# A change to a kernel

A Trainium2 kernel in Tile for eight cores. Each change is traced through the code before it is run; then its result is given, and at the end why.

## The inputs

From the reference program:

~~~python
kernel_name = 'mk_prb_d1_jaxref_r4_11a978'
~~~

The reference program's inputs, by name, type and shape, before any split over the cores:

~~~text
L0_attn_x: bfloat16 [1, 4096, 256]
L0_attn_wq: bfloat16 [256, 256]
L0_attn_wk: bfloat16 [256, 256]
L0_attn_wv: bfloat16 [256, 256]
L0_attn_wgq: bfloat16 [256, 128]
L0_attn_wgk: bfloat16 [256, 128]
L0_attn_wgv: bfloat16 [256, 128]
L0_attn_r_out_w: bfloat16 [128, 256]
L0_attn_gate_local_w: bfloat16 [16, 16]
L0_attn_gate_remote_w: bfloat16 [16, 16]
L0_attn_w_out: bfloat16 [256, 256]
L0_ffn_Wr: bfloat16 [8, 256]
L0_ffn_W1: bfloat16 [8, 1024, 256]
L0_ffn_W2: bfloat16 [8, 256, 1024]
L0_ffn_W3: bfloat16 [8, 1024, 256]
~~~

## The kernel

This version passes the check below. Lines that stand in the diff are not repeated here, as marked.

~~~python
# ... lines 1 to 3 stand in the diff
from concourse import mybir
G = [list(range(8))]
BF = mybir.dt.bfloat16
F32 = mybir.dt.float32
F16 = mybir.dt.float16
AF = mybir.ActivationFunctionType
OP = mybir.AluOpType
AX = mybir.AxisListType
C = 112
NE = 7
def input_shard_spec():
    s = ("core_a", "core_b", "hbm")
# ... lines 16 to 22 stand in the diff
    p = np.arange(128)[:, None]
    f = np.arange(128)[None, :]
    ident = (p == f).astype(np.float32)
    tri = (p <= f).astype(np.float32)
    ones = np.ones((128, 128), np.float32)
    poolm = np.zeros((128, 2), np.float32)
    poolm[:64, 0] = 1 / 64
    poolm[64:, 1] = 1 / 64
    i = np.arange(64)[None, :]
    band = ((p > i) & (p <= i + 64)).astype(np.float32)
    band2 = np.concatenate([band, band], 1)
    cb = np.concatenate([ident, tri, ones, band2, poolm], 1).astype(bf)
    tab = np.zeros((8, 128, 128 + 512), np.float32)
    t = np.arange(512)[None, :]
    for r in range(8):
        b0 = band2.copy()
        if r == 0:
# ... lines 40 to 121 stand in the diff
            for j in range(4):
                T.transpose(t[:, j * 128:(j + 1) * 128], xb[:, j, k * 128:(k + 1) * 128], ident)
            A.copy(xT[:, k, :], t[:])
        wrT = sb.tile([128, 2, 8], BF, name="wrT")
# ... lines 126 to 132 stand in the diff
        for j in range(4):
            for k in range(2):
                T.matmul(lg[:, j * 8:(j + 1) * 8], xT[:, k, j * 128:(j + 1) * 128], wrT[:, k, :], start=(k == 0), stop=(k == 1))
        swr = sb.tile([128, 8], F32, name="swr")
        V.tensor_copy(swr[:], lg[:, 32:40])
        l = sb.tile([128, 4, 8], F32, name="l")
# ... lines 139 to 145 stand in the diff
        oh = sb.tile([128, 4, 7], BF, name="oh")
        rev = cft[:, 9:37].rearrange("p (j e) -> p j e", j=4)
        V.tensor_reduce(mx[:], l[:, :, 1:8], AX.X, OP.max)
        V.tensor_tensor(w_[:], l[:, :, 1:8], mx[:].unsqueeze(2).to_broadcast([128, 4, 7]), OP.is_equal)
# ... lines 150 to 170 stand in the diff
        g0 = sb.tile([128, 4], F32, name="g0")
        ge = sb.tile([128, 4], F32, name="ge")
        ma = sb.tile([128, 4], F32, name="ma")
# ... lines 174 to 324 stand in the diff
                T.matmul(sc[r][64 * eo:64 * eo + 64, :], GKT[32 * r:32 * r + 32, :], GQ[32 * r:32 * r + 32, eo, :], start=True, stop=True)
        pls = []
        for r in range(4):
            pe = sb.tile([128, 512], BF, name=f"pel{r}")
# ... lines 329 to 334 stand in the diff
            t = ps((128, 272))
            for jj in range(2):
                j = jp * 2 + jj
                for r in range(4):
                    T.matmul(t[:, jj * 136 + r * 34:jj * 136 + (r + 1) * 34], pls[r][:, j * 128:(j + 1) * 128],
                             GVx[:, r, :, :].rearrange("p e d -> p (e d)"), start=True, stop=True)
            tv = t[:].rearrange("p (j h d) -> p j h d", j=2, d=17)
            ls = rlsum[:, 2 * jp:2 * jp + 2, :]
            V.tensor_copy(ls, tv[:, :, :, 16])
            rl = wk.tile([128, 2, 8], F32, name="rl2")
            V.reciprocal(rl[:], ls)
# ... lines 346 to 402 stand in the diff
                T.matmul(a[:], wall[0][:, f, k * 128:(k + 1) * 128], own[:, k, :], start=(k == 0), stop=(k == 1))
            for k in range(2):
                T.matmul(b[:], wall[0][:, f, 256 + k * 128:384 + k * 128], own[:, k, :], start=(k == 0), stop=(k == 1))
# ... lines 406 to 422 stand in the diff
                a, b = ps((128, 4 * C)), ps((128, 4 * C))
                for i in range(4):
                    f = q * 4 + i
# ... lines 426 to 445 stand in the diff
            for i in range(2):
                cc.wait_inc(cc.sems[i], 16, acquire=[fin[i]])
        ov = out[0].rearrange("(r j p) d -> p r j d", r=8, p=128)
        for i in range(2):
            for jj in range(2):
                eng = nc.sync if jj == 0 else nc.scalar
                eng.dma_start(out=ov[:, :, 2 * i + jj, :], in_=fin[i][:, :, jj * 256:(jj + 1) * 256])
~~~

## The check

Each version is built for the chip and then run in the instruction-level simulator with its race detector on. The run must end, and the outputs must be finite and agree with the reference within bounds. A version can fail by a data race, a semaphore race, a deadlock, NaN or inf, wrong values, a read of memory that it has not written, or a refusal by the build. The simulator fills memory that was never written with NaN and refuses most reads of bytes that still belong to an earlier tile. Tile gives a tile its slot at its first write; tiles of one tag take their slots in the order in which the code first writes them, while other ready work may be reordered; a deadlock over slots is found when the kernel is built. The race detector takes semaphore waits and drains, with what follows from them, as order. Queue order serves between TensorE's matmuls and transposes, except in the row-tile case below; on another engine it does not order a compute instruction's write after an earlier compute instruction's read, whatever the distance. It also counts as data races, when nothing orders them, two engines on one PSUM bank and 32-partition quadrant, reads included; two matmuls from different row tiles of one tiling mode into one bank and quadrant; and two Pool instructions in which different Q7 cores both read or both write the same 16 partitions, the cores being counted from each operand's start partition. A wait on an engine's compute instruction covers its earlier compute instructions. Most reads of SBUF or PSUM bytes last written under another tensor's name are refused, padding included.

## Change 1, to the kernel above

~~~diff
--- before.py
+++ after.py
@@ -1,3 +1,4 @@
+from contextlib import ExitStack
 import numpy as np
 import ml_dtypes
 import concourse.bass as bass
@@ -16,7 +17,7 @@
     return {
         "L0_ffn_W1": (None, s, None),
         "L0_ffn_W3": (None, s, None),
-        "L0_ffn_W2": (None, None, s),
+        "L0_ffn_W2": (None, s, None),
     }
 def _consts():
     bf = ml_dtypes.bfloat16
@@ -40,82 +41,132 @@
             b0[:64] = 0
         tab[r, :, :128] = b0
         tab[r, :, 128:] = (p % 64) <= (r * 8 + t // 64)
-    ch = np.concatenate([np.broadcast_to(np.arange(C * NE)[None, :], (128, C * NE)), ident, ones], 1).astype(np.float16)
-    cf = np.zeros((128, 2 + NE + 28 + 1), np.float32)
+    cf = np.zeros((128, 46), np.float32)
     cf[:, 0] = 0.25 * ((np.arange(128) % 32) < 16)
     cf[:, 1] = 0.25 * ((np.arange(128) % 32) >= 16)
     cf[:, 2:2 + NE] = np.arange(128)[:, None] + C * np.arange(NE)[None, :]
     cf[:, 9:37] = np.tile(7 - np.arange(7), 4)[None, :]
     cf[:, 37] = -0.5
-    return cb, tab.astype(bf), ch, cf
+    cf[:, 38:46] = (np.arange(128)[:, None] // 16) == np.arange(8)[None, :]
+    return cb, tab.astype(bf), cf
 def kernel(tc, ins, outs):
     nc = tc.nc
     out = outs[0]
     V, A, P_, T = nc.vector, nc.scalar, nc.gpsimd, nc.tensor
     x = ins["L0_attn_x"][0]
-    cb, tab, ch, cf = _consts()
+    cb, tab, cf = _consts()
     cb_d = nc.inline_tensor(cb, name="cb_d")
     tab_d = nc.inline_tensor(tab, name="tab_d")
-    ch_d = nc.inline_tensor(ch, name="ch_d")
     cf_d = nc.inline_tensor(cf, name="cf_d")
     pid = nc.sync.partition_id()
     with tc.sbuf_pool(name="sb", bufs=1) as sb, tc.sbuf_pool(name="wk", bufs=2) as wk, \
             tc.psum_pool(name="ps", bufs=6) as pp, tc.psum_pool(name="pa", bufs=1) as pa:
         def ps(shape=(128, 512), dt=F32):
             return pp.tile(list(shape), dt, name="psb", tag="ps")
-        xb = sb.tile([128, 4, 256], BF, name="xb")
-        xh = sb.tile([64, 256], BF, name="xh")
-        nc.sync.dma_start(out=xb[:], in_=x[bass.ds(pid * 512, 512), :].rearrange("(j p) d -> p j d", p=128))
-        nc.sync.dma_start(out=xh[:], in_=x[bass.ds((pid * 512 + 4032) % 4096, 64), :])
         cbt = sb.tile([128, cb.shape[1]], BF, name="cbt")
         nc.scalar.dma_start(out=cbt[:], in_=cb_d[:, :])
         ident, tri, ones, band, poolm = cbt[:, 0:128], cbt[:, 128:256], cbt[:, 256:384], cbt[:, 384:512], cbt[:, 512:514]
         w13 = sb.tile([128, 2, 8, 256], BF, name="w13", tag="sA")
-        w1, w3 = w13[:, 0], w13[:, 1]
-        w2 = sb.tile([128, 8, 2, 128], BF, name="w2", tag="sB")
-        for s in (slice(0, 1), slice(1, 8)):
-            nc.sync.dma_start(out=w1[:, s], in_=ins["L0_ffn_W1"][s].rearrange("e f d -> f e d"))
-            nc.sync.dma_start(out=w3[:, s], in_=ins["L0_ffn_W3"][s].rearrange("e f d -> f e d"))
-            nc.sync.dma_start(out=w2[:, s], in_=ins["L0_ffn_W2"][s].rearrange("e (b p) f -> p e b f", p=128))
-        cft = sb.tile([128, cf.shape[1]], F32, name="cft")
-        nc.scalar.dma_start(out=cft[:], in_=cf_d[:, :])
-        wr = sb.tile([8, 256], BF, name="wr")
-        nc.scalar.dma_start(out=wr[:], in_=ins["L0_ffn_Wr"][:, :])
+        w2 = sb.tile([128, 2, 1024], BF, name="w2", tag="sB")
+        W1d, W3d = ins["L0_ffn_W1"], ins["L0_ffn_W3"]
+        W2d = ins["L0_ffn_W2"][:, :, :].rearrange("e d f -> (e d) f").rearrange("(g p) f -> p g f", p=128)
+        xb = sb.tile([128, 4, 256], BF, name="xb")
+        xh = sb.tile([64, 256], BF, name="xh")
         wts = {}
-        for nm in ("wq", "wk", "wv", "wgq", "wgk", "wgv", "w_out"):
+        def wload(eng, nm):
             d = ins["L0_attn_" + nm]
             t = sb.tile([128, 2, d.shape[1]], BF, name="t_" + nm)
-            nc.scalar.dma_start(out=t[:], in_=d[:, :].rearrange("(k p) n -> p k n", p=128))
+            eng.dma_start(out=t[:], in_=d[:, :].rearrange("(k p) n -> p k n", p=128))
             wts[nm] = t
-        rout = sb.tile([128, 256], BF, name="rout")
-        nc.gpsimd.dma_start(out=rout[:], in_=ins["L0_attn_r_out_w"][:, :])
-        gw = sb.tile([128, 2, 256], BF, name="gw")
-        for i, nm in enumerate(("gate_local_w", "gate_remote_w")):
-            nc.gpsimd.dma_start(out=gw[:, i, :], in_=ins["L0_attn_" + nm][:, :].rearrange("h d -> (h d)").unsqueeze(0).to_broadcast([128, 256]))
-        cht = sb.tile([128, ch.shape[1]], F16, name="cht")
-        nc.gpsimd.dma_start(out=cht[:], in_=ch_d[:, :])
-        io16, id16, on16 = cht[:, 0:C * NE], cht[:, C * NE:C * NE + 128], cht[:, C * NE + 128:C * NE + 256]
+        nc.scalar.dma_start(out=w13[:, 0, 0], in_=W1d[0])
+        nc.scalar.dma_start(out=w13[:, 1, 0], in_=W3d[0])
+        nc.sync.dma_start(out=xb[:], in_=x[bass.ds(pid * 512, 512), :].rearrange("(j p) d -> p j d", p=128))
+        nc.sync.dma_start(out=xh[:], in_=x[bass.ds((pid * 512 + 4032) % 4096, 64), :])
+        nc.sync.dma_start(out=w2[:, 0], in_=W2d[:, 0])
+        cft = sb.tile([128, cf.shape[1]], F32, name="cft")
+        nc.gpsimd.dma_start(out=cft[:], in_=cf_d[:, :])
+        wr = sb.tile([8, 256], BF, name="wr")
+        nc.gpsimd.dma_start(out=wr[:], in_=ins["L0_ffn_Wr"][:, :])
+        wload(nc.scalar, "wq")
+        wload(nc.scalar, "wk")
+        for s_ in (slice(1, 4), slice(4, 8)):
+            nc.sync.dma_start(out=w13[:, 0, s_], in_=W1d[s_].rearrange("e f d -> f e d"))
+            nc.sync.dma_start(out=w13[:, 1, s_], in_=W3d[s_].rearrange("e f d -> f e d"))
+            if s_.start == 1:
+                wload(nc.sync, "wv")
+                wload(nc.sync, "wgq")
+        nc.sync.dma_start(out=w2[:, 1], in_=W2d[:, 1])
+        gw = sb.tile([128, 2, 2], BF, name="gw")
+        with nc.allow_non_contiguous_dma(reason="tiny gate columns"):
+            for i, nm in enumerate(("gate_local_w", "gate_remote_w")):
+                nc.gpsimd.dma_start(out=gw[:, i, :], in_=ins["L0_attn_" + nm][:, :].rearrange("(k h) d -> (h d) k", k=2))
         tabt = sb.tile([128, 640], BF, name="tabt")
         nc.sync.dma_start(out=tabt[:], in_=tab_d[bass.ds(pid, 1), :, :].rearrange("o p f -> p (o f)"))
         lmask = tabt[:, 128:640]
+        for nm in ("wgk", "wgv", "w_out"):
+            wload(nc.sync, nm)
+        rout = sb.tile([128, 256], BF, name="rout")
+        nc.sync.dma_start(out=rout[:], in_=ins["L0_attn_r_out_w"][:, :])
         st = sb.tile([128, 5, 6], F32, name="st")
         mv = sb.tile([128, 5, 2], F32, name="mv")
         rs = sb.tile([128, 5], F32, name="rs")
         nh = sb.tile([128, 5], F32, name="nh")
         P_.memset(nh[:], -0.5)
-        P_.memset(mv[:], 0.0)
+        P_.memset(mv[:], 1.0)
+        P_.tensor_tensor(rs[:], mv[:, :, 1], nh[:], OP.pow)
+        mine = [sb.tile([128, 768], BF, name=f"mine{e}") for e in range(8)]
+        wall = [sb.tile([128, 8, 768], BF, name=f"wall{e}") for e in range(8)]
+        pl_mine = sb.tile([128, 2, 8], BF, name="pl_mine")
+        pl_all = sb.tile([128, 8, 16], BF, name="pl_all")
+        es = ExitStack()
+        cc = es.enter_context(tc.collective(replica_groups=G, shared_outs=[pl_all[:]] + [w[:] for w in wall], sems=9))
+        es.enter_context(tc.manual_schedule(engines={mybir.EngineType.PE, mybir.EngineType.Activation, mybir.EngineType.DVE}))
+        def w13T(e, evac):
+            t = ps((128, 512), BF)
+            for b in range(2):
+                T.transpose(t[:, b * 128:(b + 1) * 128], w13[:, 0, e, b * 128:(b + 1) * 128], ident)
+                T.transpose(t[:, 256 + b * 128:384 + b * 128], w13[:, 1, e, b * 128:(b + 1) * 128], ident)
+            evac(mine[e][:, 0:512], t[:])
+        def w2T(g, evac):
+            t = ps((128, 8, 4, 32), BF)
+            for f in range(8):
+                T.transpose(t[:, f].rearrange("p e d -> p (e d)"), w2[:, g, f * 128:(f + 1) * 128], ident)
+            for i in range(4):
+                evac(mine[g * 4 + i][:, 512:768].rearrange("p (f d) -> p f d", d=32), t[:, :, i, :])
+        def send(e):
+            cc.remote_dma_broadcast_einops(wall[e][:], mine[e][:], remote_sem=cc.sems[e], repeat="R p f -> S p R f")
+        def w2v(e, f):
+            return wall[e][:, :, 512 + f * 32:544 + f * 32]
+        w13T(0, A.copy)
+        V.bn_stats(st[:, 0, :], xb[:, 0, :])
+        V.bn_stats(st[:, 1, :], xb[:, 1, :])
+        w2T(0, A.copy)
+        send(0)
         for j in range(4):
-            V.bn_stats(st[:, j, :], xb[:, j, :])
+            if j >= 2:
+                V.bn_stats(st[:, j, :], xb[:, j, :])
             V.bn_aggr(mv[:, j, :], st[:, j, :])
         V.bn_stats(st[0:64, 4, :], xh[:])
         V.bn_aggr(mv[0:64, 4, :], st[0:64, 4, :])
-        P_.tensor_scalar(rs[:], mv[:, :, 1], 1e-5, None, OP.add)
+        V.tensor_scalar(rs[:], mv[:, :, 1], 1e-5, None, OP.add)
         P_.tensor_tensor(rs[:], rs[:], nh[:], OP.pow)
-        xn = sb.tile([128, 4, 256], BF, name="xn")
-        xnh = sb.tile([64, 256], BF, name="xnh")
-        for j in range(4):
-            V.tensor_scalar(xn[:, j, :], xb[:, j, :], mv[:, j, 0:1], rs[:, j:j + 1], OP.subtract, OP.mult)
-        V.tensor_scalar(xnh[:], xh[:], mv[0:64, 4, 0:1], rs[0:64, 4:5], OP.subtract, OP.mult)
+        io16 = sb.tile([128, C * NE], F16, name="io16")
+        P_.iota(io16[:], [[1, C * NE]], base=0, channel_multiplier=0, allow_small_or_imprecise_dtypes=True)
+        io16 = io16[:]
+        idon = sb.tile([128, 256], F16, name="idon")
+        P_.tensor_copy(idon[:, 0:128], ident)
+        P_.memset(idon[:, 128:256], 1.0)
+        id16, on16 = idon[:, 0:128], idon[:, 128:256]
+        Vx = sb.tile([128, 8, 16, 17], BF, name="Vx")
+        P_.memset(Vx[:, :, :, 16:17], 1.0)
+        mfull = sb.tile([128, 2, 4, 128], BF, name="mfull")
+        P_.tensor_copy(mfull[:, 0, 1:4, :], band.unsqueeze(1).to_broadcast([128, 3, 128]))
+        P_.tensor_copy(mfull[:, 1, :, :], band.unsqueeze(1).to_broadcast([128, 4, 128]))
+        P_.tensor_copy(mfull[:, 0, 0, :], tabt[:, 0:128])
+        GVx = sb.tile([128, 4, 2, 17], BF, name="GVx")
+        P_.memset(GVx[:], 0.0)
+        P_.memset(GVx[0:64, :, 0, 16:17], 1.0)
+        P_.memset(GVx[64:128, :, 1, 16:17], 1.0)
         xT = sb.tile([128, 2, 512], BF, name="xT")
         for k in range(2):
             t = ps(dt=BF)
@@ -126,7 +177,9 @@
         t = ps((128, 16), BF)
         for k in range(2):
             T.transpose(t[:, k * 8:(k + 1) * 8], wr[:, k * 128:(k + 1) * 128], ident[0:8, 0:8])
-        V.tensor_copy(wrT[:].rearrange("p k e -> p (k e)"), t[:])
+        A.copy(wrT[:].rearrange("p k e -> p (k e)"), t[:])
+        w13T(1, A.copy)
+        send(1)
         lg = ps((128, 64))
         for k in range(2):
             T.matmul(lg[:, 32:40], ones, wrT[:, k, :], start=(k == 0), stop=(k == 1))
@@ -139,7 +192,29 @@
         mb = mv[:, 0:4, 0:1].to_broadcast([128, 4, 8])
         V.tensor_tensor(l[:], mb, swr[:].unsqueeze(1).to_broadcast([128, 4, 8]), OP.mult)
         V.tensor_tensor(l[:], lg[:, 0:32].rearrange("p (j e) -> p j e", j=4), l[:], OP.subtract)
+        xn = sb.tile([128, 4, 256], BF, name="xn")
+        xnh = sb.tile([64, 256], BF, name="xnh")
+        for j in range(4):
+            V.tensor_scalar(xn[:, j, :], xb[:, j, :], mv[:, j, 0:1], rs[:, j:j + 1], OP.subtract, OP.mult)
+        V.tensor_scalar(xnh[:], xh[:], mv[0:64, 4, 0:1], rs[0:64, 4:5], OP.subtract, OP.mult)
         V.tensor_tensor(l[:], l[:], rs[:, 0:4].unsqueeze(2).to_broadcast([128, 4, 8]), OP.mult)
+        xnT = sb.tile([128, 2, 576], BF, name="xnT")
+        own = xnT[:, :, 64:576]
+        for k in range(2):
+            t = ps(dt=BF)
+            for j in range(4):
+                T.transpose(t[:, j * 128:(j + 1) * 128], xn[:, j, k * 128:(k + 1) * 128], ident)
+            V.tensor_copy(xnT[:, k, 64:576], t[:])
+        t = ps((128, 128), BF)
+        for k in range(2):
+            T.transpose(t[:, k * 64:(k + 1) * 64], xnh[:, k * 128:(k + 1) * 128], ident[0:64, 0:64])
+        A.copy(xnT[:, :, 0:64], t[:].rearrange("p (k t) -> p k t", k=2))
+        t = ps((128, 16))
+        for k in range(2):
+            for j in range(4):
+                T.matmul(t[:, k * 8 + 2 * j:k * 8 + 2 * j + 2], xn[:, j, k * 128:(k + 1) * 128], poolm, start=True, stop=True)
+        A.copy(pl_mine[:].rearrange("p k c -> p (k c)"), t[:])
+        cc.remote_dma_broadcast_einops(pl_all[:], pl_mine[:].rearrange("p k c -> p (k c)"), remote_sem=cc.sems[8], repeat="R p f -> S p R f")
         mx = sb.tile([128, 4], F32, name="mx")
         m2 = sb.tile([128, 4], F32, name="m2")
         w_ = sb.tile([128, 4, 7], F32, name="w_")
@@ -150,21 +225,10 @@
         V.tensor_tensor(w_[:], w_[:], rev, OP.mult)
         V.tensor_reduce(m2[:], w_[:], AX.X, OP.max)
         V.tensor_tensor(oh[:], rev, m2[:].unsqueeze(2).to_broadcast([128, 4, 7]), OP.is_equal)
-        pc = ps((128, 32))
-        T.matmul(pc[:, 0:28], tri, oh[:].rearrange("p j e -> p (j e)"), start=True, stop=False, skip_group_check=True)
-        for i in range(3):
-            n = 3 - i
-            T.matmul(pc[:, 7 * (i + 1):28].rearrange("p (j e) -> p j e", e=7), ones, oh[:, i:i + 1, :].to_broadcast([128, n, 7]),
-                     start=False, stop=(i == 2), skip_group_check=True)
         pos = sb.tile([128, 4], F32, name="pos")
         kb = sb.tile([128, 4], F32, name="kb")
         key = sb.tile([128, 4], F32, name="key")
-        V.tensor_tensor(w_[:], pc[:, 0:28].rearrange("p (j e) -> p j e", j=4), oh[:], OP.mult)
-        V.tensor_reduce(pos[:], w_[:], AX.X, OP.add)
         V.tensor_scalar(kb[:], m2[:], -float(C), float(7 * C - 1), OP.mult, OP.add)
-        V.tensor_scalar(key[:], pos[:], float(C), 1200.0, OP.is_gt, OP.mult)
-        V.tensor_tensor(key[:], key[:], pos[:], OP.add)
-        V.tensor_tensor(key[:], key[:], kb[:], OP.add)
         gx = sb.tile([128, 4, 8], F32, name="gx")
         pz = sb.tile([128, 4], F32, name="pz")
         pt = sb.tile([128, 4], F32, name="pt")
@@ -174,151 +238,141 @@
         V.tensor_tensor(ma[:], mx[:], l[:, :, 0], OP.max)
         P_.tensor_tensor(gx[:], l[:], ma[:].unsqueeze(2).to_broadcast([128, 4, 8]), OP.subtract)
         P_.tensor_tensor(pt[:], mx[:], ma[:], OP.subtract)
+        Qeo = sb.tile([128, 2, 2, 512], BF, name="Qeo")
+        KT = sb.tile([128, 2, 576], BF, name="KT")
+        def qk(hh):
+            t = ps()
+            for k in range(2):
+                T.matmul(t[:], wts["wq"][:, k, hh * 128:(hh + 1) * 128], own[:, k, :], start=(k == 0), stop=(k == 1))
+            for eo in range(2):
+                A.activation(Qeo[:, hh, eo, :], t[:], AF.Identity, scale=cft[:, eo:eo + 1])
+            for lo, hi in ((0, 320), (320, 576)):
+                t = ps((128, hi - lo))
+                for k in range(2):
+                    T.matmul(t[:], wts["wk"][:, k, hh * 128:(hh + 1) * 128], xnT[:, k, lo:hi], start=(k == 0), stop=(k == 1))
+                V.tensor_copy(KT[:, hh, lo:hi], t[:])
+        def vproj(n2):
+            t = ps()
+            for i in range(2):
+                n = n2 * 2 + i
+                for k in range(2):
+                    T.matmul(t[:, i * 256:(i + 1) * 256], xnT[:, k, 64 * n:64 * n + 128], wts["wv"][:, k, :], start=(k == 0), stop=(k == 1))
+            V.tensor_copy(Vx[:, 2 * n2:2 * n2 + 2, :, 0:16], t[:].rearrange("p (n h d) -> p n h d", n=2, h=16))
+        def scores(bh, hh):
+            sc = [ps() for _ in range(4)]
+            for i in range(4):
+                n = bh * 4 + i
+                for r in range(4):
+                    T.matmul(sc[r][:, i * 128:(i + 1) * 128].rearrange("p (e q) -> p e q", e=2), KT[32 * r:32 * r + 32, hh, 64 * n:64 * n + 128],
+                             Qeo[32 * r:32 * r + 32, hh, :, 64 * n:64 * n + 64], start=True, stop=True)
+            pes = []
+            for r in range(4):
+                pe = wk.tile([128, 4, 2, 64], BF, name="pe", tag="pe", bufs=8)
+                A.activation(pe[:].rearrange("p n e q -> p (n e q)"), sc[r][:], AF.Exp)
+                V.tensor_tensor(pe[:].rearrange("p n e q -> p n (e q)"), pe[:].rearrange("p n e q -> p n (e q)"), mfull[:, bh], OP.mult)
+                pes.append(pe)
+            return pes
+        def pvmm(bh, hh, pes, pv):
+            for r in range(4):
+                for i in range(4):
+                    n = bh * 4 + i
+                    for eo in range(2):
+                        h = hh * 8 + r * 2 + eo
+                        T.matmul(pv[64 * (n % 2):64 * (n % 2) + 64, i // 2, h * 17:h * 17 + 17], pes[r][:, i, eo, :], Vx[:, n, h, :],
+                                 start=True, stop=True)
+        att = sb.tile([128, 4, 256], BF, name="att")
+        lsum = sb.tile([128, 4, 16], F32, name="lsum")
+        gts = sb.tile([128, 4, 2, 16], F32, name="gts")
+        def pvfin(bh, pv):
+            pvv = pv[:, :, 0:272].rearrange("p j (h d) -> p j h d", d=17)
+            ls = lsum[:, 2 * bh:2 * bh + 2, :]
+            V.tensor_copy(ls, pvv[:, :, :, 16])
+            rl = wk.tile([128, 2, 16], F32, name="rl")
+            V.reciprocal(rl[:], ls)
+            V.tensor_tensor(rl[:], rl[:], gts[:, 2 * bh:2 * bh + 2, 0, :], OP.mult)
+            for jj in range(2):
+                V.tensor_tensor(att[:, 2 * bh + jj, :].rearrange("p (h d) -> p h d", d=16), pvv[:, jj, :, 0:16],
+                                rl[:, jj, :].unsqueeze(2).to_broadcast([128, 16, 16]), OP.mult)
+        qk(0)
+        w13T(2, A.copy)
+        send(2)
+        p00 = scores(0, 0)
+        pc = ps((128, 32))
+        T.matmul(pc[:, 0:28], tri, oh[:].rearrange("p j e -> p (j e)"), start=True, stop=False, skip_group_check=True)
+        for i in range(3):
+            n = 3 - i
+            T.matmul(pc[:, 7 * (i + 1):28].rearrange("p (j e) -> p j e", e=7), ones, oh[:, i:i + 1, :].to_broadcast([128, n, 7]),
+                     start=False, stop=(i == 2), skip_group_check=True)
         A.activation(gx[:], gx[:], AF.Exp)
         A.activation(pt[:], pt[:], AF.Exp)
+        qk(1)
+        V.tensor_tensor(w_[:], pc[:, 0:28].rearrange("p (j e) -> p j e", j=4), oh[:], OP.mult)
+        V.tensor_reduce(pos[:], w_[:], AX.X, OP.add)
+        V.tensor_scalar(key[:], pos[:], float(C), 1200.0, OP.is_gt, OP.mult)
+        V.tensor_tensor(key[:], key[:], pos[:], OP.add)
+        V.tensor_tensor(key[:], key[:], kb[:], OP.add)
+        p01 = scores(0, 1)
+        for n2 in range(4):
+            vproj(n2)
+        G2 = sb.tile([128, 2, 2, 8], BF, name="G2")
+        for hh in range(2):
+            for i in range(2):
+                P_.tensor_tensor(G2[:, hh, i, :], cft[:, 38:46], gw[:, i, hh:hh + 1].to_broadcast([128, 8]), OP.mult)
+        t = ps((128, 4, 2, 16))
+        for j in range(4):
+            for hh in range(2):
+                for eo in range(2):
+                    T.matmul(t[:, j, :, hh * 8:hh * 8 + 8], Qeo[:, hh, eo, j * 128:(j + 1) * 128], G2[:, hh, :, :],
+                             start=(eo == 0), stop=(eo == 1))
+        A.activation(gts[:], t[:], AF.Tanh, scale=2.0)
+        P_.tensor_scalar(gts[:], gts[:], 0.5, 0.5, OP.mult, OP.add)
         V.tensor_reduce(pz[:], gx[:], AX.X, OP.add)
         V.reciprocal(pz[:], pz[:])
         P_.tensor_tensor(g0[:], gx[:, :, 0], pz[:], OP.mult)
         P_.tensor_tensor(ge[:], pt[:], pz[:], OP.mult)
         P_.tensor_tensor(pz[:], g0[:], ge[:], OP.add)
         P_.tensor_scalar(pz[:], pz[:], 1e-9, None, OP.max)
+        pv = pa.tile([128, 2, 512], F32, name="pv", tag="acc")
+        pvmm(0, 0, p00, pv)
+        w13T(3, A.copy)
+        send(3)
+        p10 = scores(1, 0)
+        pvmm(0, 1, p01, pv)
+        pvfin(0, pv)
+        GQ = sb.tile([128, 2, 512], BF, name="GQ")
+        t = ps()
+        for k in range(2):
+            T.matmul(t[:], wts["wgq"][:, k, :], own[:, k, :], start=(k == 0), stop=(k == 1))
+        for eo in range(2):
+            A.activation(GQ[:, eo, :], t[:], AF.Identity, scale=cft[:, eo:eo + 1])
+        cc.wait_inc(cc.sems[8], 16, acquire=[pl_all[:]])
+        plc = sb.tile([128, 2, 64], BF, name="plc")
+        P_.tensor_copy(plc[:].rearrange("p k (r c) -> p k r c", c=8), pl_all[:].rearrange("p r (k c) -> p k r c", c=8))
+        p11 = scores(1, 1)
         V.reciprocal(pz[:], pz[:])
         P_.tensor_tensor(g0[:], g0[:], pz[:], OP.mult)
         P_.tensor_tensor(ge[:], ge[:], pz[:], OP.mult)
-        mine = [sb.tile([128, 768], BF, name=f"mine{e}") for e in range(8)]
-        wall = [sb.tile([128, 8, 768], BF, name=f"wall{e}") for e in range(8)]
-        pl_mine = sb.tile([128, 2, 8], BF, name="pl_mine")
-        pl_all = sb.tile([128, 8, 16], BF, name="pl_all")
-        for e in range(8):
-            t = ps((128, 768), BF)
-            for b in range(2):
-                T.transpose(t[:, b * 128:(b + 1) * 128], w1[:, e, b * 128:(b + 1) * 128], ident)
-                T.transpose(t[:, 256 + b * 128:384 + b * 128], w3[:, e, b * 128:(b + 1) * 128], ident)
-                T.transpose(t[:, 512 + b * 128:640 + b * 128], w2[:, e, b, :], ident)
-            if e % 2 == 0:
-                V.tensor_copy(mine[e][:], t[:])
-            else:
-                A.copy(mine[e][:], t[:])
-        t = ps((128, 16))
-        for k in range(2):
-            for j in range(4):
-                T.matmul(t[:, k * 8 + 2 * j:k * 8 + 2 * j + 2], xn[:, j, k * 128:(k + 1) * 128], poolm, start=True, stop=True)
-        V.tensor_copy(pl_mine[:].rearrange("p k c -> p (k c)"), t[:])
-        with tc.collective(replica_groups=G, shared_outs=[pl_all[:]] + [w[:] for w in wall], sems=9) as cc:
-            def send(e):
-                cc.remote_dma_broadcast_einops(wall[e][:], mine[e][:], remote_sem=cc.sems[e], repeat="R p f -> S p R f")
-            send(0)
-            cc.remote_dma_broadcast_einops(pl_all[:], pl_mine[:].rearrange("p k c -> p (k c)"), remote_sem=cc.sems[8], repeat="R p f -> S p R f")
-            for e in range(1, 8):
-                send(e)
-            cc.wait_inc(cc.sems[8], 16, acquire=[pl_all[:]])
-            for e in range(8):
-                cc.wait_inc(cc.sems[e], 16, acquire=[wall[e][:]])
-        xnT = sb.tile([128, 2, 576], BF, name="xnT")
-        for k in range(2):
-            t = ps(dt=BF)
-            for j in range(4):
-                T.transpose(t[:, j * 128:(j + 1) * 128], xn[:, j, k * 128:(k + 1) * 128], ident)
-            V.tensor_copy(xnT[:, k, 64:576], t[:])
-        t = ps((128, 128), BF)
-        for k in range(2):
-            T.transpose(t[:, k * 64:(k + 1) * 64], xnh[:, k * 128:(k + 1) * 128], ident[0:64, 0:64])
-        V.tensor_copy(xnT[:, :, 0:64], t[:].rearrange("p (k t) -> p k t", k=2))
-        own = xnT[:, :, 64:576]
-        Qeo = sb.tile([128, 2, 8, 2, 64], BF, name="Qeo")
-        KT = sb.tile([128, 2, 576], BF, name="KT")
-        for hh in range(2):
-            t = ps()
-            for k in range(2):
-                T.matmul(t[:], wts["wq"][:, k, hh * 128:(hh + 1) * 128], own[:, k, :], start=(k == 0), stop=(k == 1))
-            for eo in range(2):
-                A.activation(Qeo[:, hh, :, eo, :], t[:].rearrange("p (n q) -> p n q", n=8), AF.Identity, scale=cft[:, eo:eo + 1])
-            for lo, hi in ((0, 320), (320, 576)):
-                t = ps((128, hi - lo))
-                for k in range(2):
-                    T.matmul(t[:], wts["wk"][:, k, hh * 128:(hh + 1) * 128], xnT[:, k, lo:hi], start=(k == 0), stop=(k == 1))
-                V.tensor_copy(KT[:, hh, lo:hi], t[:])
-        Vx = sb.tile([128, 8, 16, 17], BF, name="Vx")
-        P_.memset(Vx[:, :, :, 16:17], 1.0)
-        for n2 in range(4):
-            t = ps()
-            for i in range(2):
-                n = n2 * 2 + i
-                for k in range(2):
-                    T.matmul(t[:, i * 256:(i + 1) * 256], xnT[:, k, 64 * n:64 * n + 128], wts["wv"][:, k, :], start=(k == 0), stop=(k == 1))
-            V.tensor_copy(Vx[:, 2 * n2:2 * n2 + 2, :, 0:16], t[:].rearrange("p (n h d) -> p n h d", n=2, h=16))
-        GQ = sb.tile([128, 2, 512], BF, name="GQ")
-        t = ps()
-        for k in range(2):
-            T.matmul(t[:], wts["wgq"][:, k, :], own[:, k, :], start=(k == 0), stop=(k == 1))
-        for eo in range(2):
-            A.activation(GQ[:, eo, :], t[:], AF.Identity, scale=cft[:, eo:eo + 1])
-        Wg = sb.tile([128, 2, 32], BF, name="Wg")
-        gtmp = sb.tile([128, 2, 2, 256], F32, name="gtmp", tag="sC")
-        gred = sb.tile([128, 2, 32], F32, name="gred")
-        for i in range(2):
-            P_.tensor_tensor(gtmp[:, :, i, :], wts["wq"][:], gw[:, i, :].unsqueeze(1).to_broadcast([128, 2, 256]), OP.mult)
-        V.tensor_reduce(gred[:].rearrange("p k h -> p (k h)"), gtmp[:].rearrange("p k i (h d) -> p (k i h) d", d=16), AX.X, OP.add)
-        P_.tensor_copy(Wg[:], gred[:])
-        gts = sb.tile([128, 4, 32], F32, name="gts")
-        t = ps((128, 128))
+        S = sb.tile([128, 4, C * NE], BF, name="S")
+        dg = sb.tile([128, 4, 128], F16, name="dg")
         for j in range(4):
-            for k in range(2):
-                T.matmul(t[:, j * 32:(j + 1) * 32], own[:, k, j * 128:(j + 1) * 128], Wg[:, k, :], start=(k == 0), stop=(k == 1))
-        A.activation(gts[:].rearrange("p j h -> p (j h)"), t[:], AF.Tanh, scale=0.5)
-        P_.tensor_scalar(gts[:], gts[:], 0.5, 0.5, OP.mult, OP.add)
-        mfull = sb.tile([128, 2, 4, 128], BF, name="mfull")
-        P_.tensor_copy(mfull[:, 0, 0, :], tabt[:, 0:128])
-        P_.tensor_copy(mfull[:, 0, 1:4, :], band.unsqueeze(1).to_broadcast([128, 3, 128]))
-        P_.tensor_copy(mfull[:, 1, :, :], band.unsqueeze(1).to_broadcast([128, 4, 128]))
-        att = sb.tile([128, 4, 256], BF, name="att")
-        lsum = sb.tile([128, 4, 16], F32, name="lsum")
-        for bh in range(2):
-            pv = pa.tile([128, 2, 512], F32, name="pv", tag="acc")
-            for hh in range(2):
-                sc = [ps() for _ in range(4)]
-                for i in range(4):
-                    n = bh * 4 + i
-                    for r in range(4):
-                        T.matmul(sc[r][:, i * 128:(i + 1) * 128], KT[32 * r:32 * r + 32, hh, 64 * n:64 * n + 128],
-                                 Qeo[32 * r:32 * r + 32, hh, n, :, :].rearrange("p e q -> p (e q)"), start=True, stop=True)
-                for r in range(4):
-                    pe = wk.tile([128, 4, 2, 64], BF, name="pe", tag="pe", bufs=5)
-                    A.activation(pe[:].rearrange("p n e q -> p (n e q)"), sc[r][:], AF.Exp)
-                    V.tensor_tensor(pe[:].rearrange("p n e q -> p n (e q)"), pe[:].rearrange("p n e q -> p n (e q)"), mfull[:, bh], OP.mult)
-                    for i in range(4):
-                        n = bh * 4 + i
-                        for eo in range(2):
-                            h = hh * 8 + r * 2 + eo
-                            T.matmul(pv[64 * (n % 2):64 * (n % 2) + 64, i // 2, h * 17:h * 17 + 17], pe[:, i, eo, :], Vx[:, n, h, :],
-                                     start=True, stop=True)
-            pvv = pv[:, :, 0:272].rearrange("p j (h d) -> p j h d", d=17)
-            ls = lsum[:, 2 * bh:2 * bh + 2, :]
-            V.tensor_copy(ls, pvv[:, :, :, 16])
-            rl = wk.tile([128, 2, 16], F32, name="rl")
-            V.reciprocal(rl[:], ls)
-            V.tensor_tensor(rl[:], rl[:], gts[:, 2 * bh:2 * bh + 2, 0:16], OP.mult)
-            for jj in range(2):
-                V.tensor_tensor(att[:, 2 * bh + jj, :].rearrange("p (h d) -> p h d", d=16), pvv[:, jj, :, 0:16],
-                                rl[:, jj, :].unsqueeze(2).to_broadcast([128, 16, 16]), OP.mult)
-        plc = sb.tile([128, 2, 64], BF, name="plc")
-        V.tensor_copy(plc[:].rearrange("p k (r c) -> p k r c", c=8), pl_all[:].rearrange("p r (k c) -> p k r c", c=8))
+            V.tensor_scalar(S[:, j, :], io16, key[:, j:j + 1], None, OP.is_equal)
+            V.tensor_scalar(dg[:, j, :], id16, key[:, j:j + 1], None, OP.mult)
         GKT = sb.tile([128, 64], BF, name="GKT")
-        t = ps((128, 64))
-        for k in range(2):
-            T.matmul(t[:], wts["wgk"][:, k, :], plc[:, k, :], start=(k == 0), stop=(k == 1))
-        V.tensor_copy(GKT[:], t[:])
-        GVx = sb.tile([128, 4, 2, 17], BF, name="GVx")
-        P_.memset(GVx[:], 0.0)
-        P_.memset(GVx[0:64, :, 0, 16:17], 1.0)
-        P_.memset(GVx[64:128, :, 1, 16:17], 1.0)
-        t = ps((128, 128))
+        t = ps((128, 256))
+        for k in range(2):
+            T.matmul(t[:, 0:64], wts["wgk"][:, k, :], plc[:, k, :], start=(k == 0), stop=(k == 1))
         for eo in range(2):
             for k in range(2):
-                T.matmul(t[64 * eo:64 * eo + 64, :], plc[:, k, :], wts["wgv"][:, k, :], start=(k == 0), stop=(k == 1))
+                T.matmul(t[64 * eo:64 * eo + 64, 128:256], plc[:, k, :], wts["wgv"][:, k, :], start=(k == 0), stop=(k == 1))
+        V.tensor_copy(GKT[:], t[:, 0:64])
         for eo in range(2):
             V.tensor_copy(GVx[64 * eo:64 * eo + 64, :, eo, 0:16],
-                          t[64 * eo:64 * eo + 64, :].rearrange("p (r e d) -> p r e d", e=2, d=16)[:, :, eo, :])
+                          t[64 * eo:64 * eo + 64, 128:256].rearrange("p (r e d) -> p r e d", e=2, d=16)[:, :, eo, :])
+        w2T(1, V.tensor_copy)
+        w13T(4, V.tensor_copy)
+        send(4)
+        pv = pa.tile([128, 2, 512], F32, name="pv", tag="acc")
+        pvmm(1, 0, p10, pv)
         sc = [ps() for _ in range(4)]
         for r in range(4):
             for eo in range(2):
@@ -329,6 +383,17 @@
             A.activation(pe[:], sc[r][:], AF.Exp)
             V.tensor_tensor(pe[:], pe[:], lmask, OP.mult)
             pls.append(pe)
+        pvmm(1, 1, p11, pv)
+        pvfin(1, pv)
+        xg = sb.tile([128, 2, C * NE], BF, name="xg", tag="sC")
+        HC = C * NE // 2
+        def gather(k, hf, evac):
+            t = ps((128, HC))
+            for j in range(4):
+                T.matmul(t[:], xn[:, j, k * 128:(k + 1) * 128], S[:, j, hf * HC:(hf + 1) * HC], start=(j == 0), stop=(j == 3))
+            evac(xg[:, k, hf * HC:(hf + 1) * HC], t[:])
+        gather(0, 0, A.copy)
+        gather(1, 0, A.copy)
         rem = sb.tile([128, 4, 128], BF, name="rem")
         rlsum = sb.tile([128, 4, 8], F32, name="rlsum")
         for jp in range(2):
@@ -346,57 +411,54 @@
             for jj in range(2):
                 V.tensor_tensor(rem[:, 2 * jp + jj, :].rearrange("p (h d) -> p h d", d=16), tv[:, jj, :, 0:16],
                                 rl[:, jj, :].unsqueeze(2).to_broadcast([128, 8, 16]), OP.mult)
+        w13T(5, A.copy)
+        send(5)
+        gather(0, 1, A.copy)
+        gather(1, 1, A.copy)
+        w13T(6, A.copy)
+        send(6)
+        w13T(7, A.copy)
+        send(7)
+        for e in range(8):
+            cc.wait_inc(cc.sems[e], 16, acquire=[wall[e][:]])
         remT = sb.tile([128, 512], BF, name="remT")
-        t = ps(dt=BF)
-        for j in range(4):
-            T.transpose(t[:, j * 128:(j + 1) * 128], rem[:, j, :], ident)
-        A.copy(remT[:], t[:])
-        for jp in range(2):
-            t = ps()
-            for jj in range(2):
-                j = jp * 2 + jj
-                T.matmul(t[:, jj * 256:(jj + 1) * 256], remT[:, j * 128:(j + 1) * 128], rout[:], start=True, stop=True)
-            rg = wk.tile([128, 2, 16, 16], BF, name="rg")
-            for jj in range(2):
-                V.tensor_tensor(rg[:, jj], t[:, jj * 256:(jj + 1) * 256].rearrange("p (h d) -> p h d", d=16),
-                                gts[:, 2 * jp + jj, 16:32].unsqueeze(2).to_broadcast([128, 16, 16]), OP.mult)
-            V.tensor_tensor(att[:, 2 * jp:2 * jp + 2, :], att[:, 2 * jp:2 * jp + 2, :], rg[:].rearrange("p j h d -> p j (h d)"), OP.add)
         attT = sb.tile([128, 2, 512], BF, name="attT")
-        for k in range(2):
-            t = ps(dt=BF)
-            for j in range(4):
-                T.transpose(t[:, j * 128:(j + 1) * 128], att[:, j, k * 128:(k + 1) * 128], ident)
-            A.copy(attT[:, k, :], t[:])
         base = sb.tile([128, 4, 256], F32, name="base", tag="sB")
-        for jp in range(2):
-            t = ps()
-            for jj in range(2):
-                j = jp * 2 + jj
+        def tail_attn(step):
+            if step == 0:
+                t = ps(dt=BF)
+                for j in range(4):
+                    T.transpose(t[:, j * 128:(j + 1) * 128], rem[:, j, :], ident)
+                V.tensor_copy(remT[:], t[:])
+            elif step == 1:
+                for jp in range(2):
+                    t = ps()
+                    for jj in range(2):
+                        j = jp * 2 + jj
+                        T.matmul(t[:, jj * 256:(jj + 1) * 256], remT[:, j * 128:(j + 1) * 128], rout[:], start=True, stop=True)
+                    rg = wk.tile([128, 2, 16, 16], BF, name="rg")
+                    for jj in range(2):
+                        V.tensor_tensor(rg[:, jj], t[:, jj * 256:(jj + 1) * 256].rearrange("p (h d) -> p h d", d=16),
+                                        gts[:, 2 * jp + jj, 1, :].unsqueeze(2).to_broadcast([128, 16, 16]), OP.mult)
+                    V.tensor_tensor(att[:, 2 * jp:2 * jp + 2, :], att[:, 2 * jp:2 * jp + 2, :], rg[:].rearrange("p j h d -> p j (h d)"), OP.add)
+            elif step == 2:
                 for k in range(2):
-                    T.matmul(t[:, jj * 256:(jj + 1) * 256], attT[:, k, j * 128:(j + 1) * 128], wts["w_out"][:, k, :], start=(k == 0), stop=(k == 1))
-            V.tensor_tensor(base[:, 2 * jp:2 * jp + 2, :], t[:].rearrange("p (j d) -> p j d", j=2), xb[:, 2 * jp:2 * jp + 2, :], OP.add)
-        S = sb.tile([128, 4, C * NE], BF, name="S")
-        dg = sb.tile([128, 4, 128], F16, name="dg")
-        for j in range(4):
-            V.tensor_scalar(S[:, j, :], io16, key[:, j:j + 1], None, OP.is_equal)
-            V.tensor_scalar(dg[:, j, :], id16, key[:, j:j + 1], None, OP.mult)
-        xg = sb.tile([128, 2, C * NE], BF, name="xg", tag="sC")
-        HC = C * NE // 2
-        for k in range(2):
-            for hf in range(2):
-                t = ps((128, HC))
-                for j in range(4):
-                    T.matmul(t[:], xn[:, j, k * 128:(k + 1) * 128], S[:, j, hf * HC:(hf + 1) * HC], start=(j == 0), stop=(j == 3))
-                A.copy(xg[:, k, hf * HC:(hf + 1) * HC], t[:])
-        t = ps((C, 512))
-        for j in range(4):
-            T.matmul(t[:, j * 128:(j + 1) * 128], on16[:, 0:C], dg[:, j, :], start=True, stop=True)
+                    t = ps(dt=BF)
+                    for j in range(4):
+                        T.transpose(t[:, j * 128:(j + 1) * 128], att[:, j, k * 128:(k + 1) * 128], ident)
+                    V.tensor_copy(attT[:, k, :], t[:])
+            elif step == 3:
+                for jp in range(2):
+                    t = ps()
+                    for jj in range(2):
+                        j = jp * 2 + jj
+                        for k in range(2):
+                            T.matmul(t[:, jj * 256:(jj + 1) * 256], attT[:, k, j * 128:(j + 1) * 128], wts["w_out"][:, k, :], start=(k == 0), stop=(k == 1))
+                    V.tensor_tensor(base[:, 2 * jp:2 * jp + 2, :], t[:].rearrange("p (j d) -> p j d", j=2), xb[:, 2 * jp:2 * jp + 2, :], OP.add)
+        h0 = sb.tile([128, 8, 512], BF, name="h0", tag="sA")
         krow = sb.tile([C, 512], F16, name="krow")
-        V.tensor_copy(krow[:], t[:])
         ST = sb.tile([C, NE, 512], BF, name="ST")
-        for e in range(NE):
-            V.tensor_scalar(ST[:, e, :], krow[:], cft[0:C, 2 + e:3 + e], None, OP.is_equal)
-        h0 = sb.tile([128, 8, 512], BF, name="h0", tag="sA")
+        tail_attn(0)
         for f in range(8):
             a, b = ps(), ps()
             for k in range(2):
@@ -406,17 +468,25 @@
             sa = wk.tile([128, 512], BF, name="sa", tag="sa", bufs=3)
             A.activation(sa[:], a[:], AF.Silu)
             V.tensor_tensor(h0[:, f, :], b[:], sa[:], OP.mult)
+            if f in (1, 3, 5):
+                tail_attn((f + 1) // 2)
+            if f == 6:
+                t = ps((C, 512))
+                for j in range(4):
+                    T.matmul(t[:, j * 128:(j + 1) * 128], on16[:, 0:C], dg[:, j, :], start=True, stop=True)
+                A.copy(krow[:], t[:])
         for jp in range(2):
             t = ps()
             for jj in range(2):
                 j = jp * 2 + jj
                 for f in range(8):
-                    T.matmul(t[:, jj * 256:(jj + 1) * 256], h0[:, f, j * 128:(j + 1) * 128], wall[0][:, f, 512:768], start=(f == 0), stop=(f == 7))
+                    T.matmul(t[:, jj * 256:(jj + 1) * 256], h0[:, f, j * 128:(j + 1) * 128], w2v(0, f), start=(f == 0), stop=(f == 7))
             for jj in range(2):
                 j = jp * 2 + jj
                 V.scalar_tensor_tensor(base[:, j, :], t[:, jj * 256:(jj + 1) * 256], g0[:, j:j + 1], base[:, j, :], OP.mult, OP.add)
         acc = pa.tile([128, 4, 256], F32, name="acc", tag="acc")
-        for e in range(NE):
+        hs = {}
+        def up(e):
             W = wall[e + 1]
             h = wk.tile([128, 8, C], BF, name="h", tag="h", bufs=2)
             for q in range(2):
@@ -426,20 +496,35 @@
                     for dst, o in ((a, 0), (b, 256)):
                         for k in range(2):
                             T.matmul(dst[:, i * C:(i + 1) * C], W[:, f, o + k * 128:o + (k + 1) * 128], xg[:, k, e * C:(e + 1) * C], start=(k == 0), stop=(k == 1))
-                sa = wk.tile([128, 4 * C], BF, name="sa2", tag="sa2", bufs=3)
+                sa = wk.tile([128, 4 * C], BF, name="sa2", tag="sa", bufs=3)
                 A.activation(sa[:], a[:], AF.Silu)
                 V.tensor_tensor(h[:, q * 4:(q + 1) * 4, :].rearrange("p f c -> p (f c)"), b[:], sa[:], OP.mult)
+            V.tensor_scalar(ST[:, e, :], krow[:], cft[0:C, 2 + e:3 + e], None, OP.is_equal)
+            hs[e] = h
+        ys = {}
+        def down(e):
             y = ps((C, 256))
             for f in range(8):
-                T.matmul(y[:], h[:, f, :], W[:, f, 512:768], start=(f == 0), stop=(f == 7))
+                T.matmul(y[:], hs[e][:, f, :], w2v(e + 1, f), start=(f == 0), stop=(f == 7))
             ysb = wk.tile([C, 256], BF, name="ysb", tag="ysb", bufs=2)
             A.copy(ysb[:], y[:])
+            ys[e] = ysb
+        def comb(e):
             for j in range(4):
-                T.matmul(acc[:, j, :], ST[:, e, j * 128:(j + 1) * 128], ysb[:], start=(e == 0 and j % 2 == 0), stop=(e == NE - 1), skip_group_check=True)
+                T.matmul(acc[:, j, :], ST[:, e, j * 128:(j + 1) * 128], ys[e][:], start=(e == 0 and j % 2 == 0), stop=(e == NE - 1), skip_group_check=True)
+        up(0)
+        for e in range(NE):
+            if e + 1 < NE:
+                up(e + 1)
+            down(e)
+            if e:
+                comb(e - 1)
+        comb(NE - 1)
         ob = [sb.tile([128, 2, 256], BF, name=f"ob{i}") for i in range(2)]
         fin = [wall[1 + i][:, :, 0:512] for i in range(2)]
         for j in range(4):
             V.scalar_tensor_tensor(ob[j // 2][:, j % 2, :], acc[:, j, :], ge[:, j:j + 1], base[:, j, :], OP.mult, OP.add)
+        es.close()
         with tc.collective(replica_groups=G, shared_outs=fin, sems=2) as cc:
             for i in range(2):
                 cc.remote_dma_broadcast_einops(fin[i], ob[i][:].rearrange("p j d -> p (j d)"), remote_sem=cc.sems[i], repeat="R p f -> S p R f")
~~~

### Trace

1. The diff, hunk by hunk.
   - The import of `ExitStack`.
   - The shard spec of W2 moves from the last axis to the middle one.
   - Constants: `ch` goes, and `cf` grows to 46 columns with a head mask in 38:46.
   - Loads are reordered; `w2` becomes `[128, 2, 1024]`, `gw` `[128, 2, 2]`.
   - `mine`, `wall`, `pl_*` and the collective move to the front, with a manual schedule for PE, Activation and DVE.
   - `io16`, `idon`, `Vx`, `mfull` and `GVx` are built on Pool.
   - Attention becomes functions; `pe` has 8 slots; gates come from `Qeo` and `G2`.
   - Sends are spread out and the waits sit before `h0`. The tail is interleaved with the `h0` loop.
   - `sa2` joins tag `sa`, and the expert loop is skewed by one.

2. W2 layout. With spec `(None, s, None)` a core holds `[8, 32, 1024]`; `"(e d) f"` is 256 rows, `(g p)` gives two groups, so partition p = (e%4)*32+d. In `w2T(g)`, `t` is 8*4*32 BF = 2048 bytes, one bank. The transpose of block f gives t[p,f,i,d] = W2[4g+i, d, 128f+p]. `evac` puts it at column 512+32f+d of `mine[4g+i]`. After the broadcast `w2v(e, f)` is `[128, 8, 32]`, with free index r*32+d, the full output column. The partition is 128f+p. `h0[:, f, :]` comes from `wall[0][:, f, ...]`, rank f's W1 rows 128f+p. The contraction agrees at f=0, 4 and 7. g=0 fills experts 0..3, g=1 fills 4..7, and `send(4)` follows `w2T(1, ...)`.

3. Is that operand legal in the matmul? `T.matmul(y[:], hs[e][:, f, :], w2v(e + 1, f), ...)` has a `[C, 256]` output and a moving operand `[128, 8, 32]`, with steps 768 and 1. Counts agree, 256 each, and the partition comes from dim 0. Other matmuls rearrange the output to the moving shape, as `scores` does with `"p (e q) -> p e q"`; here the shapes differ in rank. The hardware form is start plus step/count pairs, so the operand is encodable. Whether the builder compares ranks is not printed; this stays a residual refusal risk.

4. Gates. `G2[p, hh, i, c]` is the mask p//16==c times `gw[p, i, hh]`. The gate DMA `"(k h) d -> (h d) k"` puts head k*8+h, dim d at partition h*16+d, which matches q channel hh*128+p. Summing the two `Qeo` halves gives 0.25 q, so the logit is 0.25 q·w. The old `scale=0.5` on q·w becomes `scale=2.0`: equal. The output `t[:, j, :, hh*8:hh*8+8]` covers all 128 columns. Each start/stop pair closes before the next `start`. By the Trainium skill's PSUM page a start clears bits over the bank and leaves data, so finished groups survive. `gts[:, ..., 0, :]` and `1, :` match old 0:16 and 16:32.

5. Does the merged tile for `GKT` and `GVx` conflict? One bank: columns 0:64 on 128 partitions, then 128:256 on 64*eo rows. The three groups run one after another on full-K row tiles, and only V reads, after PE. Closed.

6. PSUM slots in program order, six of tag `ps`. `scores(0, 0)` takes four and `pc` a fifth; `qk(1)` needs three more in turn. The four `sc` are freed by Exp on Activation, which stands before `qk(1)`'s activations. `pc` is freed by V's `w_` multiply, after the V copies of `qk(1)`; those need only PE's matmuls, for which the freed `sc` slots suffice. No cycle. Tag `acc` has one slot of two banks: pv, then pv after `pvfin(0, pv)`, then `acc` after `pvfin(1, pv)`. 6+2 = 8 banks.

7. `pe` slots, 8. `p00` and `p01` fill them; `p10` is first written after `pvmm(0, 0, p00, pv)` has been issued on PE, `p11` after `pvmm(0, 1, p01, pv)`. `p00`'s readers precede `scores(1, 0)` in PE order, so the slots free. `pvmm(0, 0, ...)` stands above `scores(1, 0)`, and `pvmm(0, 1, ...)` above `scores(1, 1)`.

8. Expert skew. Order: up(0), up(1), down(0), up(2), down(1), comb(0), up(3), down(2), comb(1), and at the end down(6), comb(5), comb(6). `h` has two slots: up(2) reuses h0's after down(0). `ysb` has two: down(2) reuses slot 0 after comb(0). `ST[:, e]` is written in `up(e)`, from `krow`, copied at f == 6. comb(0) comes first and carries `start` for j=0 and j=2; j=1 and j=3 find bits cleared in their bank. `stop` at e=6 is last. Closed.

9. Tags across phases. `h0` (`sA`) is first written after `w13T(7, A.copy)` reads `w13`; `base` (`sB`) in step 3, after `w2T(1)`. `xg` is now alone in `sC`. `tail_attn(0)` runs before the loop and 1, 2, 3 at f=1, 3, 5, so `base` exists before the `scalar_tensor_tensor` after it.

10. First writes. `mv` is memset to 1.0, so `rs[64:, 4]` is finite. `mine` columns 0:512 come from `w13T`, 512:768 from `w2T`. `GVx` is zeroed whole before V fills `0:16`. `mfull`'s three copies cover it. `cft[:, 38:46]` arrives with the one load of `cft`. `io16` counts to 783, exact in fp16. All Pool operands (`gts`, `plc`, `pl_all`, `G2`, `idon`) are in SBUF. `GVx[64:128]` memsets put different Pool cores on those partitions from the whole memset; the bytes overlap as one tile, so Tile's write-after-write tracking puts a wait there.

11. Waits across cores. The pooled send stands before `cc.wait_inc(cc.sems[8], 16, ...)`, and its data depend only on local work ahead. Sends 4..7 follow that wait, but no peer's pooled send depends on them. The eight expert waits stand after `send(7)`. A cycle would need a wait lifted above an own send; the engine that carries them is not printed, and written order gives none. `es.close()` leaves the schedule, then the collective, before `fin` is reopened on `wall[1]` and `wall[2]`, whose readers are all written before.

12. In-order engines: does V block on later PE work? V's `S` and `dg` need `key`, finished earlier; `GKT` needs `plc`, Pool, after the remote wait. Second `V.reciprocal(pz[:])` needs Pool's max, which needs V's first one, earlier. No backward edge.

13. Space. Larger: `pe` +3072, `G2` +64. Smaller: `sa2` −2688, `gw` −992 after padding, `gtmp` to `xg` −960, `Wg` and `gred` −384. `cht` 2080 is replaced by 1568+512; `cft` grows by 32. Net −1856 bytes: it shrinks, and the previous version fitted.

14. Weighing. No data race, slot cycle or wrong index was found. The riskiest new access is the read of `wall` through `w2v`, ordered by `cc.wait_inc(cc.sems[e], 16, acquire=[wall[e][:]])`. What remains is the rank mismatch of step 3 (a refusal) and the unseen placing of the waits (a hang). The forecast is a pass.

Verdict before the run: it passes the check (chance of passing: 73 in 100).

### Result

The version passed the check.

## Why change 1 passed

A near version deadlocked:

~~~text
concourse.bass_interp.DeadlockException: Deadlock detected!
Tile pe_433 (needed by I-434, InstActivation from kernel.py::271) is waiting for a slot of tag 'pe' (without tag= or offset=, a tile's tag is its name) of pool 'wk' (bufs=6); all of that tag's slots are held by pe_370, pe_373, pe_376, pe_379, pe_427, pe_430.
Tile psb_468 (needed by I-469, InstMatmult from kernel.py::325) is waiting for a slot of tag 'ps' of pool 'ps' (bufs=6); all of that tag's slots are held by psb_409, psb_410, psb_439, psb_445, psb_451, psb_457.
If the tiles on a line above must be live at the same time, raise bufs= for their tag or give some of them another tag.
[cut]
~~~

From that version to this one:

~~~diff
--- before.py
+++ after.py
@@ -268,5 +268,5 @@
             pes = []
             for r in range(4):
-                pe = wk.tile([128, 4, 2, 64], BF, name="pe", tag="pe", bufs=6)
+                pe = wk.tile([128, 4, 2, 64], BF, name="pe", tag="pe", bufs=8)
                 A.activation(pe[:].rearrange("p n e q -> p (n e q)"), sc[r][:], AF.Exp)
                 V.tensor_tensor(pe[:].rearrange("p n e q -> p n (e q)"), pe[:].rearrange("p n e q -> p n (e q)"), mfull[:, bh], OP.mult)
~~~

The easiest place to break was the slot count of tag `pe`. `scores(0, 0)` and `scores(0, 1)` write four `pe` tiles each before `pvmm(0, 0, p00, pv)`, the first reader that frees any. So eight must live at once, and `bufs=8` supplies them. `scores(1, 0)` then reuses the slots of `p00`, whose last readers are already written ahead of it on TensorE. `tc.manual_schedule` names PE, Activation and DVE, and the code writes their work in this order.

The near version differs only in `bufs=6`. By the message, `pe_433` waits while six tiles hold the tag; likely these are the four of `p00` and the first two of `p01`, making `pe_433` the third of `p01`. Its Exp cannot run, so `sc[2]` and `sc[3]` (likely `psb_409` and `psb_410`) stay held. VectorE stands at the mask multiply behind that Exp, so the four `vproj` tiles are not copied out. That fills all six `ps` slots, and `psb_468`, likely the gate tile, waits as a seventh. TensorE stops there, ahead of the `pvmm(0, 0, ...)` that would free `p00`.

The deciding rule, that a tile waits until a slot of its tag is released, comes from the message. Tile finds this at build time, so nothing reaches a chip.

The trace in hindsight. The forecast was right. Step 7 decided it: `p00` and `p01` fill the eight slots, and `p10` is written only after the readers of `p00`. Step 6 stopped at `qk(1)` and did not count `ps` through `scores(0, 1)`, four `vproj` tiles and the gate tile, where the near version jammed. The net of −1856 bytes in step 13 recounts correctly.

The pass settles the rank doubt of step 3: the builder accepts `w2v` as a moving operand. It also settles the hang left open in step 11, which rested on an unseen engine; by default `cc.wait_inc` executes nothing and holds no engine, and later accesses to the acquired buffers wait.

To carry over. When a change keeps written order on several engines and delays the readers of a rotating tag, count the tiles written before the first freeing reader, compare with `bufs`, and follow the PSUM tiles stuck behind a missing slot.
